# A change to a kernel

A Trainium2 kernel in raw Bass. Each change is traced through the code before it is run; then its result is given, and at the end why.

## The inputs

The reference program's inputs, by name, type and shape:

~~~text
x: float32 [3125, 256]
src: int32 [100000]
dst: int32 [100000]
edge_attr_32: float32 [100000, 32]
edge_type_3: int32 [100000]
L0_gnn_W_layer: float32 [256, 256]
L0_gnn_b_layer: float32 [256]
L0_gnn_w_a1: float32 [1, 256]
L0_gnn_b_a1: float32 [1]
L0_gnn_w_a2: float32 [1, 256]
L0_gnn_b_a2: float32 [1]
L0_ffn_attention_mask: float32 [8, 1, 1, 256]
L0_ffn_wr: float32 [256, 1]
L0_ffn_br: float32 [1]
L0_ffn_w1: float32 [256, 1024]
L0_ffn_b1: float32 [1024]
L0_ffn_w2: float32 [1024, 256]
L0_ffn_b2: float32 [256]
L1_gnn_weights: float32 [3, 3, 256, 256]
L1_gnn_roots: float32 [3, 256, 256]
L1_gnn_biases: float32 [3, 256]
L1_gnn_edge_w: float32 [32, 256]
L1_gnn_edge_b: float32 [256]
L1_ffn_Wr: float32 [256, 8]
L1_ffn_br: float32 [8]
L1_ffn_W1: float32 [8, 256, 512]
L1_ffn_b1: float32 [8, 512]
L1_ffn_W2: float32 [8, 512, 256]
L1_ffn_b2: float32 [8, 256]
L1_ffn_gamma: float32 [256]
L1_ffn_beta: float32 [256]
~~~

## The kernel

This version passes the check below. Parts that the changes do not touch are left out, as marked.

~~~python
import math
from contextlib import ExitStack
import concourse.bass as bass
from concourse import mybir
FP32 = mybir.dt.float32
BF16 = mybir.dt.bfloat16
FP16 = mybir.dt.float16
INT32 = mybir.dt.int32
ALU = mybir.AluOpType
ACT = mybir.ActivationFunctionType
X_AXIS = mybir.AxisListType.X
ds = bass.ds
P = 128
N = 3125
D = 256
NT = -(-N // P)
NP_ = NT * P
# ... lines 18 to 20 left out
R = 3
F_ATTR = 32
LAYERS = 3
EPS = 1e-5
TOPK = max(1, int(0.5 * N)) - 1
NE, FE = 8, 512
HID = 1024
BKT_A, BKT_B = NT, R * NT
def slots_tiles(buckets):
    return -(-((E + buckets * (P - 1)) // P) // 8) * 8
TA, TB = slots_tiles(BKT_A), slots_tiles(BKT_B)
# ... lines 32 to 44 left out
NORM_ORDER = (3, 4, 0, 1, 2)
READY = [-(-((i + 1) * TB // NT) // 4) for i in range(NT)]
HC = D + 2
AC = D + 1
def build(nc, t, out):
    ctx = ExitStack()
    with ctx:
# ... lines 52 to 54 left out
        def S(name):
            if name not in sems:
                sems[name] = ctx.enter_context(nc.semaphore(name))
            return sems[name]
# ... lines 59 to 72 left out
        def due(value):
            return not isinstance(value, int) or value > 0
        class Steps:
            def __init__(self, eng, name):
                self.eng, self.name, self.n = eng, name, 0
            def did(self, ins):
                ins.then_inc(S(self.name), 1)
                self.n += 1
            def settle(self):
                self.eng.wait_ge(S(self.name), self.n)
            def run(self, ins):
                self.did(ins)
                self.settle()
# ... lines 86 to 96 left out
        x_sb = x_mem.rearrange("p (t d) -> p t d", d=D)
        xnt_mem = sb("xnt_mem", [P, NT * D + NT * HC])
        xn_mem = xnt_mem[:, 0:NT * D]
        xn = xn_mem.rearrange("p (t d) -> p t d", d=D)
        xt_mem = xnt_mem[:, NT * D:NT * D + NT * HC]
        acc_mem = sb("acc_mem", [P, (BKT_B + 1) * AC])
        acc = acc_mem.rearrange("p (w c) -> p w c", c=AC)
# ... lines 104 to 112 left out
        def z(lo, n, dt=FP32):
# ... lines 114 to 119 left out
        ident = sb("ident", [P, P])
# ... lines 121 to 125 left out
        vecs = sb("vecs", [P, 4, D])
# ... lines 127 to 160 left out
        banks = ctx.enter_context(nc.psum_tensor("banks", [P, 8 * 512], FP32))[:]
        bank = [banks[:, 512 * k:512 * (k + 1)] for k in range(8)]
# ... lines 163 to 168 left out
        o = 4 * TA
        o += TA
        tx = xn_mem[:, o:o + TA]; o += TA
        winA = xn_mem[0:1, o:o + TA].bitcast(INT32); o += TA
        assert o <= NT * D
# ... lines 174 to 176 left out
        dots = z(1056, 5 * D).rearrange("p (t d) -> p t d", d=D)
        tbl = z(32, 2 * TA).rearrange("p (t c) -> p t c", c=2)
# ... lines 179 to 184 left out
        assert o <= NT * HC
        winhot = z(4240, TA)
        a1t = z(5050, P)
        pay = acc_mem[:, (BKT_A + 1) * AC:(BKT_A + 1) * AC + 32 * HC].rearrange("p (h k c) -> p h k c", h=4, k=8)
        assert (BKT_A + 1) * AC + 32 * HC <= EREC
# ... lines 190 to 192 left out
        stats = small[:, 64:214].rearrange("p (t c) -> p t c", c=6)
        mv_mem = small[:, 214:264]
        mv = mv_mem.rearrange("p (t c) -> p t c", c=2)
# ... lines 196 to 205 stand in the diff
        key_hi, key_lo, sign, flip, above, equal, order, none = (z(2752 + 32 * k, NT) for k in range(8))
        key_i = [z(3008 + 32 * k, NT, INT32) for k in range(2)]
        ycol = z(256, 2 * D).rearrange("p (h d) -> p h d", h=2)
        xt = xt_mem[:, 0:2 * NP_].rearrange("p (k n) -> p k n", k=2)
        tok_w = small[:, 330:355]
# ... lines 211 to 220 left out
        msg = z(2048, 8 * AC).rearrange("p (h k c) -> p h k c", h=2, k=4)
# ... lines 222 to 244 left out
        h_d = dram("h_d", [NP_, HC])
        x_ds = [dram(f"x{k}_d", [NP_, D]) for k in range(2)]
        at_d = dram("at_d", [P, QB * P])
        x2_d = dram("x2_d", [NP_, D])
        baseB_d, baseA_d = dram("baseB_d", [3, EC * BKT_B], BF16), dram("baseA_d", [3, EC * BKT_A], BF16)
        SORT_B = dict(nb=BKT_B, T=TB, cols=5, bodies=EC // 20, key=keyB, base_d=baseB_d, winp=winpB, n=0)
# ... lines 251 to 256 stand in the diff
        def hot_late(g):
            return kringL[:, g % 4, :5 * BKT_B]
        def late_bank(g):
# ... lines 260 to 262 left out
        assert BODIES - SCATTERED_FIRST <= 7
# ... lines 264 to 269 left out
        def _(sp):
            for dst, name in ((src_i, "src"), (dst_i, "dst"), (rel_i, "edge_type_3")):
# ... lines 272 to 274 left out
            sp.dma_start(x_sb[:, 0:NT - 1, :], x_rows).then_inc(S("x_loaded"), 16)
            sp.dma_start(x_sb[0:LAST, NT - 1, :], t["x"][(NT - 1) * P:N, :]).then_inc(S("x_loaded"), 16)
            sp.dma_start(wl, t["W_layer_t"].rearrange("(k p) d -> p k d", p=P)).then_inc(S("att_w_loaded"), 16)
            for k, name in enumerate(("L0_gnn_b_layer", "L0_gnn_w_a1", "L0_gnn_w_a2")):
                sp.dma_start(vecs[:, k, :], t[name].rearrange("(a d) -> a d", a=1).broadcast_to([P, D]))\
                    .then_inc(S("att_w_loaded"), 16)
            for k, name in enumerate(("L0_gnn_b_a1", "L0_gnn_b_a2")):
                sp.dma_start(small[:, 320 + k:321 + k], t[name].rearrange("(a d) -> a d", a=1).broadcast_to([P, 1]))\
# ... lines 283 to 295 left out
            def load_rows(i):
                for h in range(2):
                    if i:
                        sp.wait_ge(S("rankedB"), 4 * i + 2 * h - 2)
                    rows = baseB_d[:, (2 * i + h) * 10 * BKT_B:(2 * i + h + 1) * 10 * BKT_B].rearrange("s (k c) -> s k c", k=2)
                    sp.dma_start(kringL[EP:, 2 * h:2 * h + 2, :5 * BKT_B], rows).then_inc(S(f"row{h}"), 16)
# ... lines 302 to 311 left out
            sp.wait_ge(S("x1_ready"), 1)
# ... lines 313 to 316 left out
            for t0 in range(0, NT, 5):
                sp.wait_ge(S("x2_group"), t0 // 5 + 1)
# ... lines 319 to 364 left out
            def store_state(n):
                sp.wait_ge(S("state_ready"), n + 1)
                t0 = 5 * NORM_ORDER[n]
# ... lines 368 to 416 left out
            for c in range(2):
# ... lines 418 to 424 left out
                sp.dma_start(vecs[:, c, :], t["L1_ffn_b2"][ds(e, 1), :].broadcast_to([P, D])).then_inc(S("moe_w_loaded"), 16)
            for t0 in range(0, NT, 5):
                sp.wait_ge(S("out_ready"), t0 // 5 + 1)
# ... lines 428 to 432 left out
            sp.dma_start(out[(NT - 1) * P:N, :], xn[0:LAST, NT - 1, :]).then_inc(S("out_stored"), 16)
# ... lines 434 to 437 left out
        def _(pool):
            g = nc.gpsimd
            g.memset(x_sb[:, NT - 1, :], 0.0).then_inc(S("x_zeroed"), 1)
# ... lines 441 to 464 left out
            pool.sem_inc(S("fill_ready"), 1)
# ... lines 466 to 490 left out
            for l in range(LAYERS):
# ... lines 492 to 500 left out
                def gather_x(i, quads=TURN):
                    for h in range(quads):
# ... lines 503 to 506 left out
                        pool.sem_inc(S("passed_pool"), 1)
# ... lines 508 to 515 left out
        def _(act):
            a = nc.scalar
            def sqrt_of_var(n):
                if due(n):
                    act.wait_ge(S("var_ready"), n)
                a.activation(sd, sd, ACT.Sqrt).then_inc(S("std_ready"), 1)
# ... lines 522 to 528 left out
            def make_records(i):
# ... lines 530 to 533 left out
                a.activation(rec_[:, :, 0:F_ATTR], attr_in[:, i % 2, :, :], ACT.Copy).then_inc(S("attr_hi"), 1)
                a.activation(rec_[:, :, W_SRC].bitcast(INT32), itemB[:, 0, i * 20:(i + 1) * 20].bitcast(INT32), ACT.Copy)\
                    .then_inc(S("attr_hi"), 1)
                a.activation(rec_[:, :, W_SEG], itemB[:, 1, i * 20:(i + 1) * 20], ACT.Copy).then_inc(S("attr_hi"), 1)
# ... lines 538 to 550 left out
            def put_values(Q, h):
# ... lines 552 to 554 left out
                for k in range(4):
                    c = slice(4 * Q + k, 4 * Q + k + 1)
                    a.activation(lput[:, h, k, 0, :], lone[:, h, k, :], ACT.Copy, scale=dstm[:, c]).then_inc(S("values_put"), 1)
                    a.activation(lput[:, h, k, 1, :], lone[:, h, k, :], ACT.Copy, scale=segp[:, c]).then_inc(S("values_put"), 1)
# ... lines 559 to 563 left out
            def select(o):
                for k in range(8):
# ... lines 566 to 570 left out
                    a.activation(vsel[:, k, :], seg1[:, o % 3, k, :], ACT.Copy, scale=pay[:, o % 4, k, HC - 1:HC])\
                        .then_inc(S("v_ready"), 1)
            def weigh(o):
                act.wait_ge(S("weight_ready"), o + 1)
                for k in range(8):
                    if o:
                        act.wait_ge(S("att_summed"), 8 * (o - 1) + k + 1)
                    a.activation(segw[:, k, :], seg1[:, o % 3, k, :], ACT.Copy, scale=fm[:, o % 2, 64 + k:65 + k])\
                        .then_inc(S("weighted"), 1)
            def keep_turned(o):
# ... lines 581 to 583 left out
                a.activation(onet[:, o % 2, :, :].rearrange("p k s -> p (k s)"), turned_ps, ACT.Copy).then_inc(S("onet_ready"), 1)
# ... lines 585 to 587 left out
            for s_ in range(OCTS + 3):
# ... lines 589 to 593 left out
                    act.wait_ge(S("oneh_ready"), s_ + 1)
                    keep_turned(s_)
                for i in range(SCATTERED_FIRST, BODIES):
                    if s_ == record_step(i):
# ... lines 598 to 609 stand in the diff
                            act.wait_ge(S("tok_done"), n * NT + (c - 1) * 4)
                        act.wait_ge(S("up_done"), n * 56 + c * 8 + j + 1)
                        a.activation(hid_sb[:, h, j, :m], bank[j % 4][:, :m], func, bias=b1_sb[:, j:j + 1])\
# ... lines 613 to 623 stand in the diff
            act.dma_start(vecs[:, 0, :], t["wr_mod"].rearrange("(a d) -> a d", a=1).broadcast_to([P, D]))\
                .then_inc(S("mod_v_loaded"), 16)
            act.dma_start(vecs[:, 1, :], t["L0_ffn_b2"].rearrange("(a d) -> a d", a=1).broadcast_to([P, D]))\
# ... lines 627 to 637 stand in the diff
            act.wait_ge(S("x2_ready"), 1)
            for u in range(4):
                act.wait_ge(S(f"edges_put{u}"), BODIES // 4 * 320)
            for i in range(NT):
# ... lines 642 to 644 left out
            act.wait_ge(S("state_ready"), 5)
            for l in range(LAYERS):
                def copy_attr(Q, h, n):
                    act.wait_ge(S("rec_turned"), Q + 1)
                    if due(Q - TURN + 1):
                        act.wait_ge(S("projected"), Q - TURN + 1)
                    if due(n * 16):
                        act.wait_ge(S(f"at_moved{h}"), n * 16)
                    a.activation(at[:, h, :], bank[4][:, h % 4 * P:(h % 4 + 1) * P], ACT.Copy).then_inc(S("attr_ready"), 1)
                def pack_attr(Q, h, n):
                    act.wait_ge(S(f"fed{h}"), fed_before(l, h) + n * 16 + 16)
                    if due(Q - 1):
                        act.wait_ge(S("rec_turned"), Q - 1)
                    a.activation(attc[:, h % 2, :].rearrange("p (k f) -> p k f", k=4), rec[h][:, :, 0:F_ATTR], ACT.Copy)\
# ... lines 659 to 664 left out
                def flatten(i):
# ... lines 666 to 671 left out
                    for r in range(R):
                        last = a.activation(flat[:, r, :], acc[:, R * i + r, :D], ACT.Copy,
                                            scale=inv[:, R * i + r:R * i + r + 1])
                    last.then_inc(S("flat_ready"), 1)
                def keep_flat_turned(i, b):
# ... lines 677 to 680 left out
                    a.activation(turned[:, b * 512:(b + 1) * 512], bank[7], ACT.Copy).then_inc(S("turn_copied"), 1)
# ... lines 682 to 686 left out
                for Q in range(QB + 6):
# ... lines 688 to 693 left out
                    for i in range(NT):
# ... lines 695 to 697 left out
                            act.wait_ge(S("flat_ready"), l * NT + i + 1)
                            clear_windows(R * i, R)
                        if Q == step_of(i, 3):
# ... lines 701 to 707 stand in the diff
                a.activation(gx, gx, ACT.Exp).then_inc(S("gate_exp_done"), 1)
            gate_exponent(0)
            gate_exponent(1)
            turn_all(1, 0, 10)
            gate_exponent(2)
# ... lines 713 to 719 stand in the diff
            pe.wait_ge(S("const_ready"), 1)
            def count(s):
                nb, cols, n_ = s["nb"], s["cols"], s["n"]
                before = n_ * GROUPS_B
                for half in range(2):
                    n = s["bodies"] // 2
                    def body(i):
                        for k in range(4):
                            q = (i + half * n) * 4 + k
                            pe.wait_ge(S("onehot"), before + q + 1)
                            if half == 0 and isinstance(i, int) and i == 0 and k == 0 and n_ == 1:
                                pe.wait_ge(S("counts_read"), 1)
                            m.matmul(bank[half][:4 * n, :cols * nb], pick[:, ds((i * 4 + k) * -1 + 79, 4 * n)],
                                     hot(s, k, q)[:EP], start=isinstance(i, int) and i * 4 + k == 0,
                                     stop=isinstance(i, int) and i * 4 + k == 4 * n - 1).then_inc(S("counted"), 1)
                    looped(pe, n, body)
                for half in range(2):
                    pe.wait_ge(S("rows_copied"), n_ * 2 + half + 1)
                    G = s["bodies"] * 2
                    for c in range(cols):
                        last = m.transpose(bank[2 + half][:nb, c * G:(c + 1) * G], prod[half][:G, c * nb:(c + 1) * nb],
                                           ident[:G, :G])
                    last.then_inc(S("counts_turned"), 1)
# ... lines 743 to 753 left out
                for k in range(8):
                    last = m.transpose(bank[3][:100, k * nb:(k + 1) * nb] if k * nb + nb <= 512 else
                                       bank[4][:100, (k * nb - 450):(k * nb - 450) + nb],
                                       cum[:nb, k * 100:(k + 1) * 100], ident[:nb, :nb])
                last.then_inc(S("base_turned"), 1)
                pe.wait_ge(S("winge_ready"), n_ + 1)
                for lo in (0, 512):
                    n = min(512, s["T"] - lo)
                    last = m.matmul(bank[5 + lo // 512][:, :n], ones[:nb, :], winge[:nb, lo:lo + n], start=True, stop=True)
                last.then_inc(S("win_summed"), 1)
# ... lines 764 to 798 left out
            def turn_xn(tt):
                if due(tt - 1):
                    pe.wait_ge(S("xn_turn_copied"), tt - 1)
                for k in range(2):
                    last = m.transpose(bank[4 + 3 * (tt % 2)][:, k * P:(k + 1) * P], xn[:, tt, k * P:(k + 1) * P], ident)
                last.then_inc(S("xn_turned"), 1)
            turn_xn(0)
            for tt in range(NT):
# ... lines 807 to 811 left out
                for k in range(2):
                    last = m.matmul(bank[2 + tt % 2][:, :D], xtr[:, tt % 2, k * P:(k + 1) * P], wl[:, k, :],
                                    start=(k == 0), stop=(k == 1))
                last.then_inc(S("h_made"), 1)
# ... lines 816 to 818 left out
            m.transpose(bank[7][0:1, 0:P], gmin[:, 0:1], ident).then_inc(S("head_pe"), 1)
# ... lines 820 to 822 left out
            m.transpose(bank[7][:BKT_A, 0:P], a1, ident).then_inc(S("head_pe"), 1)
            pe.wait_ge(S("head_step"), 3)
            for b in range(2):
                n = min(512, TA - 512 * b)
                last = m.matmul(bank[6 + b][:, :n], a1t[:BKT_A, :], winhot[:BKT_A, 512 * b:512 * b + n], start=True, stop=True)
            last.then_inc(S("head_pe"), 1)
            late_body(7)
            def put_columns(Q, h):
                for k in range(4):
                    pe.wait_ge(S("tiles_hot"), 4 * Q + k + 1)
                    pe.wait_ge(S("values_put"), 8 * Q + 2 * k + 2)
                    for v in range(2):
                        for b in range(2):
                            n = min(512, TA - 512 * b)
                            last = m.matmul(bank[2 * v + b][:, :n], lput[:, h, k, v, :], tone[:, h, k, 512 * b:512 * b + n],
                                            start=Q == 0 and k == 0, stop=Q == EC // 4 - 1 and k == 3)
                    last.then_inc(S("column_put"), 1)
# ... lines 840 to 843 left out
            def turn_v(o, j):
# ... lines 845 to 847 left out
                for k in range(4):
                    last = m.transpose(bank[j][:, k * P:(k + 1) * P], vsel[:, 4 * j + k, :], ident)
                last.then_inc(S("v_turned"), 1)
            def turn_onehot(o):
# ... lines 852 to 854 left out
                for k in range(8):
                    last = m.transpose(turned_ps[:, k * P:(k + 1) * P], seg1[:, o % 3, k, :], ident_b)
                last.then_inc(S("oneh_turned"), 1)
            def look_up(o):
# ... lines 859 to 862 left out
                for k in range(8):
                    last = m.matmul(bank[3][:, 2 * k:2 * k + 2], onet[:, o % 2, k, :], tbl[:, 8 * o + k, :], start=True, stop=True)
                last.then_inc(S("am_ready"), 1)
            def sum_rows(o, k):
                tile = 8 * o + k
                if tile >= 3:
                    pe.wait_ge(S("flushed"), tile - 2)
                pe.wait_ge(S("weighted"), tile + 1)
                m.matmul(bank[4 + tile % 3][:, :AC], segw[:, k, :], pay[:, o % 4, k, :AC], start=True, stop=True)\
                    .then_inc(S("att_summed"), 1)
            pe.wait_ge(S("recI_ready"), 2)
            for s_ in range(OCTS + 3):
# ... lines 875 to 889 left out
                if sums_:
                    for k in range(4, 7):
                        sum_rows(s_ - 2, k)
# ... lines 893 to 905 stand in the diff
                    return
                pe.wait_ge(S("router_ready"), step + 1)
                if step < 8:
                    m.matmul(bank[7][:, 0:15], ones, reached, start=True, stop=True).then_inc(S("router_pe"), 1)
                elif step == 8:
# ... lines 911 to 921 stand in the diff
                            last = m.matmul(bank[j % 4][:, :m_], w1_sb[:, k, j * P:(j + 1) * P], xt[:, k, ds(c * 512, m_)],
                                            start=(k == 0), stop=(k == 1))
                        last.then_inc(S("up_done"), 1)
                def down(c, h, m_):
                    pe.wait_ge(S("hid_ready"), n * 56 + c * 8 + 8)
# ... lines 927 to 940 stand in the diff
                    up(2 * i + 1, 512)
                    down(2 * i, 0, 512)
# ... lines 943 to 951 stand in the diff
                    pe.wait_ge(S("tok_added"), NT)
                def turn(Q):
                    if Q >= 4:
                        pe.wait_ge(S("attr_ready"), Q - 3)
                    pe.wait_ge(S("attr_packed"), Q + 1)
                    m.transpose(bank[4][:, Q % 4 * P:(Q % 4 + 1) * P], attc[:, Q % 2, :], ident).then_inc(S("rec_turned"), 1)
                def project(Q):
# ... lines 959 to 965 left out
                    for k in range(4):
                        rows = slice(32 * k, 32 * k + 32)
                        m.matmul(proj[:, k, :D], one16[rows, :], wb[rows, :], start=True, stop=False)
                    for k in range(4):
                        rows = slice(32 * k, 32 * k + 32)
                        last = m.matmul(proj[:, k, :D], at[rows, h, :], we[rows, :], start=False, stop=True)
                    last.then_inc(S("projected"), 1)
# ... lines 973 to 985 left out
                def turn_window(i, b):
# ... lines 987 to 995 left out
                    for r in (2 * b, 2 * b + 1):
                        rows = flat[:, r, :] if r < R else xw[:, i % 2, :]
                        for c in range(2):
                            last = m.transpose(bank[7][:, (2 * (r % 2) + c) * P:(2 * (r % 2) + c + 1) * P], rows[:, c * P:(c + 1) * P], ident)
                    last.then_inc(S("flat_turned"), 1)
                def apply(i):
# ... lines 1002 to 1005 left out
                    for r in range(8):
                        last = m.matmul(bank[7][:, :D], turned[:, r * P:(r + 1) * P], lw[:, l, r, :], start=(r == 0), stop=(r == 7))
                    last.then_inc(S("applied"), 1)
# ... lines 1009 to 1023 left out
            for tt in range(NT):
                pe.wait_ge(S("xn4_ready"), tt // 5 + 1)
                for k in range(2):
                    last = m.matmul(bank[4 + k][:, 0:1], x_sb[:, tt, k * P:(k + 1) * P], ones[:, 0:1],
                                    start=(tt == 0), stop=(tt == NT - 1))
            last.then_inc(S("rows_summed"), 1)
            pe.wait_ge(S("gate_w_loaded"), 32)
            pe.wait_ge(S("mean_ready"), 1)
            for k in range(2):
                last = m.matmul(bank[6][0:1, 0:NE], small[:, 490 + k:491 + k], wr_sb[:, k, :], start=(k == 0), stop=(k == 1))
            last.then_inc(S("logits_made"), 1)
# ... lines 1035 to 1041 left out
        def _(dve):
# ... lines 1043 to 1065 left out
            dve.sem_inc(S("items_ready"), 1)
            def count(s):
# ... lines 1068 to 1093 left out
                G = s["bodies"] * 2
# ... lines 1095 to 1108 left out
                if n_ == 0:
                    st.run(v.tensor_scalar(weighed, same, col(1), None, ALU.mult))
                    dve.sem_inc(S("order_step"), 1)
# ... lines 1112 to 1115 left out
                    dve.sem_inc(S("order_step"), 1)
# ... lines 1117 to 1139 left out
                dve.sem_inc(S("base_ready"), 1)
                if n_ == 0:
                    st.run(v.tensor_copy(col(15), bank[2][:nb, 2:3]))
                    st.run(v.tensor_scalar(small[:nb, 16:16 + NT], iota[:nb, :NT], float(R), col(15), ALU.mult, ALU.is_equal))
                    dve.sem_inc(S("order_step"), 1)
# ... lines 1145 to 1159 left out
            def rank_A(i):
                for k in range(4):
# ... lines 1162 to 1166 left out
                    v.tensor_reduce(slotg[:, k * 10:(k + 1) * 10],
                                    prod[k % 2][:, :10 * BKT_A].rearrange("p (c b) -> p c b", b=BKT_A),
                                    X_AXIS, ALU.add).then_inc(S("rank_summed"), 1)
# ... lines 1170 to 1220 left out
            def layer_norm(n, dst, done, src=x_sb, stats_made=False, group=NT, then=None, order=None):
                if not stats_made:
                    for tt in range(NT):
                        st.did(v.bn_stats(stats[:, tt, :], src[:, tt, :]))
                    st.settle()
                    for tt in range(NT):
                        st.did(v.bn_aggr(mv[:, tt, :], stats[:, tt, :]))
                st.settle()
                v.tensor_scalar(sd, mv[:, :, 1], EPS, None, ALU.add).then_inc(S("var_ready"), 1)
                if due(n):
                    dve.wait_ge(S("std_ready"), n)
                st.run(v.reciprocal(rs, sd))
                for t0 in (range(0, NT, group) if order is None else [5 * g for g in order]):
                    for tt in range(t0, t0 + group):
                        st.did(v.tensor_scalar(dst[:, tt, :], src[:, tt, :], mv[:, tt, 0:1], rs[:, tt:tt + 1],
                                               ALU.subtract, ALU.mult))
                    st.settle()
                    if then:
                        then(t0)
                    dve.sem_inc(S(done), 1)
# ... lines 1241 to 1261 left out
            for tt in range(NT):
# ... lines 1263 to 1265 left out
                v.tensor_tensor(htab[:, tt, :D], bank[2 + tt % 2][:, :D], vecs[:, 0, :], ALU.add).then_inc(S("h_read"), 1)
# ... lines 1267 to 1276 left out
            dve.sem_inc(S("head_step"), 1)
            dve.wait_ge(S("head_pe"), 1)
            st.run(v.tensor_reduce(gmin[0:1, 1:2], bank[7][0:1, 0:P], X_AXIS, ALU.max))
            dve.sem_inc(S("head_step"), 1)
# ... lines 1281 to 1284 left out
            dve.sem_inc(S("htab_ready"), 1)
            dve.wait_ge(S("head_pe"), 3)
            st.run(v.tensor_copy(a1t[:BKT_A, :], bank[7][:BKT_A, 0:P]))
            dve.sem_inc(S("head_step"), 1)
# ... lines 1289 to 1366 left out
            def logit_less(o):
                am = bank[3][:, 0:16].rearrange("p (k c) -> p k c", c=2)
                v.tensor_tensor(fm[:, o % 2, 48:56], fm[:, o % 2, 40:48], am[:, :, 1], ALU.subtract).then_inc(S("logit_ready"), 1)
# ... lines 1370 to 1373 left out
            def flush_A(o, k, wins):
                tile = 8 * o + k
                dve.wait_ge(S("att_summed"), tile + 1)
                if tile:
                    dve.wait_ge(S("flushed"), tile)
                a_ = acc_mem[:, ds(wins[k % 4], AC)]
                v.scalar_tensor_tensor(a_, a_, fm[:, o % 2, 72 + k:73 + k], bank[4 + tile % 3][:, :AC], ALU.mult, ALU.add)\
                    .then_inc(S("flushed"), 1)
# ... lines 1382 to 1421 left out
            def offsets(Q):
                return nc.values_load_multi_w_load_instructions(
                    winB[0:1, 4 * Q:4 * Q + 4], [mybir.EngineType.DVE], min_val=0, max_val=BKT_B * AC,
                    skip_runtime_bounds_check_because="the windows are clamped to the spare one as they are packed")[1]
            def flush(Q, k, wins, bank_, summed, flushed, off):
                if due(Q * 4 + k):
                    dve.wait_ge(flushed, off + Q * 4 + k)
                if k % 2 == 0:
                    dve.wait_ge(summed, off + Q * 4 + k + 2)
                a_ = acc_mem[:, ds(wins[k], AC)]
                v.tensor_tensor(a_, a_, bank_[:, :AC], ALU.add).then_inc(flushed, 1)
            dve.wait_ge(S("flushed"), TA)
# ... lines 1434 to 1455 stand in the diff
            st.run(v.tensor_scalar(coef[:, 0:1], real, -1.0, 3.0e38, ALU.add, ALU.mult))
            st.run(v.tensor_tensor(tok_w[:, NT - 1:], tok_w[:, NT - 1:], coef[:, 0:1], ALU.add))
            bits = tok_w.bitcast(INT32)
# ... lines 1459 to 1470 left out
            def largest_reached(key, first):
                st.run(v.memset(prefix, 0.0))
                for n, unit in enumerate((4096.0, 256.0, 16.0, 1.0)):
                    st.run(v.tensor_scalar(bounds, iota[:, 1:16], unit, prefix, ALU.mult, ALU.add))
                    st.run(v.tensor_tensor(at_least, key.rearrange("p (a t) -> p a t", a=1).broadcast_to([P, 15, NT]),
                                           bounds.rearrange("p (d a) -> p d a", a=1).broadcast_to([P, 15, NT]), ALU.is_ge))
                    st.run(v.tensor_reduce(reached, at_least, X_AXIS, ALU.add))
                    dve.sem_inc(S("router_ready"), 1)
                    dve.wait_ge(S("router_pe"), first + n + 1)
                    st.run(v.scalar_tensor_tensor(bounds, bank[7][:, 0:15], float(TOPK), ones[:, 0:15], ALU.is_ge, ALU.mult,
                                                  accum_out=digit))
# ... lines 1482 to 1491 left out
            dve.sem_inc(S("router_ready"), 1)
# ... lines 1493 to 1496 left out
            dve.sem_inc(S("router_ready"), 1)
# ... lines 1498 to 1500 left out
            st.run(v.scalar_tensor_tensor(equal, order, prefix, equal, ALU.is_lt, ALU.mult))
            st.run(v.tensor_tensor(above, above, equal, ALU.add))
            st.run(v.tensor_tensor(coef, above, tok_w, ALU.mult))
# ... lines 1504 to 1506 left out
            st.run(v.tensor_tensor(be_r, be_f, wb, ALU.subtract))
            st.run(v.tensor_copy(be_p[0], be_r))
            st.run(v.tensor_tensor(be_p[1], be_r, be_p[0], ALU.subtract))
# ... lines 1510 to 1519 left out
            dve.sem_inc(S("edge_w_ready"), 1)
            for tt in range(NT):
                cf = coef[:, tt:tt + 1]
                y = token_tile(0, tt)
                st.run(v.scalar_tensor_tensor(y, y, cf, xn[:, tt, :], ALU.mult, ALU.add))
                st.run(v.tensor_tensor(x_sb[:, tt, :], x_sb[:, tt, :], y, ALU.add))
                if tt % 5 == 4:
                    dve.sem_inc(S("x2_group"), 1)
# ... lines 1528 to 1534 stand in the diff
            for k in range(4):
                st.run(v.tensor_scalar(winB4[:, :, k], winpB, 7 * k, 127, ALU.logical_shift_right, ALU.bitwise_and))
            st.run(v.tensor_scalar(winB, winB, float(AC), None, ALU.mult))
            for l in range(LAYERS):
# ... lines 1539 to 1545 left out
                def compare(Q):
                    h = Q % TURN
                    dve.wait_ge(S(f"fed{h}"), fed_before(l, h) + Q // TURN * 16 + 16)
                    v.tensor_tensor(oneh[:, Q % 2, :, :], column_numbers.rearrange("p (a s) -> p a s", a=1).broadcast_to([P, 4, P]),
                                    rec[h][:, :, W_SEG:W_SEG + 1].broadcast_to([P, 4, P]), ALU.is_equal)\
# ... lines 1551 to 1560 left out
                def keep_counts(i):
# ... lines 1562 to 1565 left out
                    dve.sem_inc(S("inv_ready"), 1)
                def update(i):
# ... lines 1568 to 1571 left out
                    v.tensor_tensor(biased, bank[7][:, :D], vecs[:, l, :], ALU.add).then_inc(S("biased"), 1)
# ... lines 1573 to 1582 left out
                    at_x, at_mv = (nc.values_load_multi_w_load_instructions(
                        ordp[0:1, 4 * i + k:4 * i + k + 1], [mybir.EngineType.DVE], min_val=0, max_val=(NT - 1) * wide,
                        skip_runtime_bounds_check_because="the order of the windows is a permutation of them")[1][0]
                        for k, wide in ((1, D), (2, 2)))
                    v.tensor_copy(xn_mem[:, ds(at_x, D)], biased).then_inc(S("updated"), 1)
                    st.run(v.bn_stats(stats[:, i, :], biased))
                    st.run(v.bn_aggr(pair, stats[:, i, :]))
# ... lines 1590 to 1606 left out
                        if Q == step_of(i, 8):
                            update(i)
            dve.wait_ge(S("updated"), LAYERS * NT)
            st.run(v.tensor_scalar(xn[:, NT - 1, :], xn[:, NT - 1, :], real, None, ALU.mult))
# ... lines 1611 to 1617 stand in the diff
            st.run(v.tensor_scalar(small[:, 491:492], bank[5][:, 0:1], 1.0 / N, None, ALU.mult))
            dve.sem_inc(S("mean_ready"), 1)
            dve.wait_ge(S("logits_made"), 1)
            G = lambda a_, b_: gate[0:1, a_:b_]
            row8 = iota[0:1, 0:8]
            def softmax(dst, n):
                st.run(v.tensor_reduce(G(60, 61), dst, X_AXIS, ALU.max))
                st.run(v.tensor_scalar(dst, dst, G(60, 61), None, ALU.subtract))
                dve.sem_inc(S("gate_exp"), 1)
                if due(n):
                    dve.wait_ge(S("gate_exp_done"), n)
                st.run(v.tensor_reduce(G(60, 61), dst, X_AXIS, ALU.add))
                st.run(v.reciprocal(G(60, 61), G(60, 61)))
# ... lines 1631 to 1635 left out
            st.run(v.reciprocal(G(16, 24), G(16, 24)))
# ... lines 1637 to 1639 left out
            for c in range(2):
                st.run(v.tensor_reduce(G(48 + c, 49 + c), G(24, 32), X_AXIS, ALU.max))
# ... lines 1642 to 1648 left out
            dve.sem_inc(S("chosen"), 1)
            st.run(v.tensor_tensor(G(40, 41), G(49, 50), G(48, 49), ALU.subtract))
            dve.sem_inc(S("gate_exp"), 1)
            dve.wait_ge(S("gate_exp_done"), 3)
            st.run(v.tensor_scalar(G(41, 42), G(40, 41), 1.0, None, ALU.add))
            st.run(v.reciprocal(G(56, 57), G(41, 42)))
            st.run(v.tensor_tensor(G(57, 58), G(40, 41), G(56, 57), ALU.mult))
            dve.sem_inc(S("top_ready"), 1)
# ... lines 1657 to 1662 left out
            st.run(v.tensor_scalar(vecs[:, 0, :], vecs[:, 0, :], small[:, 494:495], None, ALU.mult))
            st.run(v.scalar_tensor_tensor(vecs[:, 1, :], vecs[:, 1, :], small[:, 495:496], vecs[:, 0, :], ALU.mult, ALU.add))
            dve.sem_inc(S("moe_w_scaled"), 1)
            dve.wait_ge(S("norm_w_loaded"), 32)
            for tt in range(NT):
                st.run(v.tensor_tensor(xn[:, tt, :], xn[:, tt, :], vecs[:, 3, :], ALU.add))
                y = token_tile(1, tt)
                st.run(v.tensor_tensor(x_sb[:, tt, :], x_sb[:, tt, :], y, ALU.add))
                norm_stats(x_sb, tt)
            def scaled(t0):
# ... lines 1673 to 1679 stand in the diff
          "L1_ffn_W2", "L1_ffn_b2", "L1_ffn_gamma", "L1_ffn_beta"]
def laid_out(inputs):
    import numpy as np
    a = {name: np.ascontiguousarray(inputs[name]) for name in INPUTS}
# ... lines 1684 to 1701 left out
~~~

## The check

Each version is built for the chip and then run in the instruction-level simulator with its race detector on. The run must end, and the outputs must be finite and agree with the reference within bounds. A version can fail by a data race, a semaphore race, a deadlock, NaN or inf, wrong values, a read of memory that it has not written, or a refusal by the build. The simulator fills memory that was never written with NaN and refuses most reads of bytes that still belong to an earlier tile. The race detector takes semaphore waits and drains, with what follows from them, as order. Queue order serves between TensorE's matmuls and transposes, except in the row-tile case below; on another engine it does not order a compute instruction's write after an earlier compute instruction's read, whatever the distance. It also counts as data races, when nothing orders them, two engines on one PSUM bank and 32-partition quadrant, reads included; two matmuls from different row tiles of one tiling mode into one bank and quadrant; and two Pool instructions in which different Q7 cores both read or both write the same 16 partitions, the cores being counted from each operand's start partition. A wait on an engine's compute instruction covers its earlier compute instructions. Most reads of SBUF or PSUM bytes last written under another tensor's name are refused, padding included.

## Change 1, to the kernel above

~~~diff
--- before.py
+++ after.py
@@ -196,10 +196,11 @@
         pair = small[:, 502:504]
         sd = small[:, 264:289]
         rs = small[:, 289:314]
-        o = NP_
+        o = 2 * 8 * 512
+        assert o >= NT * AC
         w1_sb = acc_mem[:, o:o + 2 * HID].rearrange("p (k f) -> p k f", k=2); o += 2 * HID
         w2_sb = acc_mem[:, o:o + 8 * D].rearrange("p (j d) -> p j d", d=D); o += 8 * D
-        hid_sb = acc_mem[:, o:o + 2 * 8 * 512].rearrange("p (h j n) -> p h j n", h=2, j=8); o += 2 * 8 * 512
+        hid_sb = acc_mem[:, 0:2 * 8 * 512].rearrange("p (h j n) -> p h j n", h=2, j=8)
         assert o <= EREC
         at_least = z(2336, 15 * NT).rearrange("p (d t) -> p d t", t=NT)
         bounds, reached, digit, prefix = z(2712, 15), z(2728, 15), z(2744, 1), z(2746, 1)
@@ -251,6 +252,7 @@
         SORT_A = dict(nb=BKT_A, T=TA, cols=10, bodies=EC // 40, key=keyA, base_d=baseA_d, winp=winpA, n=1)
         GROUPS_B, GROUPS_A = EC // 5, EC // 10
         BODIES = EC // 20
+        FIRST_ROWS, FIRST_TURNED = 10, 8
         def hot(s, k, q):
             width = s["cols"] * s["nb"]
             return held[:, ds(q * width, width)] if s["n"] else kring[:, k, :width]
@@ -598,12 +600,12 @@
                         make_records(i)
                 if 0 <= s_ - 1 < OCTS:
                     exponents(s_ - 1)
-            def turn_all(n, lo=0, hi=NT):
+            def turn_all(n, lo=0, hi=NT, over=2):
                 for tt in range(lo, hi):
                     act.wait_ge(S("xn_all"), n * NT + tt + 1)
-                    a.activation(xt[:, :, tt * P:(tt + 1) * P], bank[tt % 2][:, :D].rearrange("p (k n) -> p k n", k=2), ACT.Copy)\
+                    a.activation(xt[:, :, tt * P:(tt + 1) * P], bank[tt % over][:, :D].rearrange("p (k n) -> p k n", k=2), ACT.Copy)\
                         .then_inc(S("xt_copied"), 1)
-            def hidden(n, func):
+            def hidden(n, func, split=False):
                 def chunk(c, h, m):
                     for j in range(8):
                         if due((c - 1) * 4):
@@ -613,11 +615,13 @@
                             .then_inc(S("hid_ready"), 1)
                 for h in range(2):
                     chunk(h, h, 512)
+                if split:
+                    turn_all(n, FIRST_TURNED, NT, over=4)
                 with act.Fori(1, 3) as i:
                     for h in range(2):
                         chunk(2 * i + h, h, 512)
                 chunk(6, 0, NP_ - 6 * 512)
-            act.wait_ge(S("x1_ready"), 1)
+            act.wait_ge(S("flushed"), TA)
             act.dma_start(w1_sb, t["L0_ffn_w1"].rearrange("(k p) f -> p k f", p=P)).then_inc(S("mod_w_loaded"), 16)
             act.dma_start(w2_sb, t["L0_ffn_w2"].rearrange("(j p) d -> p j d", p=P)).then_inc(S("mod_w_loaded"), 16)
             act.dma_start(b1_sb, t["b1_mod"]).then_inc(S("mod_w_loaded"), 16)
@@ -627,11 +631,14 @@
                 .then_inc(S("mod_v_loaded"), 16)
             act.dma_start(br_sb, t["L0_ffn_br"].rearrange("(a d) -> a d", a=1).broadcast_to([P, 1]))\
                 .then_inc(S("mod_v_loaded"), 16)
-            sqrt_of_var(2)
-            turn_all(0)
+            act.wait_ge(S("var_ready"), 2)
+            a.activation(sd[:, :FIRST_ROWS], sd[:, :FIRST_ROWS], ACT.Sqrt).then_inc(S("std_ready"), 1)
+            turn_all(0, 0, FIRST_TURNED)
+            act.wait_ge(S("var_ready"), 3)
+            a.activation(sd[:, FIRST_ROWS:], sd[:, FIRST_ROWS:], ACT.Sqrt).then_inc(S("std_ready"), 1)
             act.wait_ge(S("mod_w_loaded"), 48)
-            hidden(0, ACT.Gelu_apprx_tanh)
-            sqrt_of_var(3)
+            hidden(0, ACT.Gelu_apprx_tanh, split=True)
+            sqrt_of_var(4)
             def clear_windows(w, n):
                 a.activation(acc_mem[:, w * AC:(w + n) * AC], zero.broadcast_to([P, n * AC]), ACT.Copy)\
                     .then_inc(S("acc_cleared"), 1)
@@ -701,7 +708,7 @@
                             keep_flat_turned(i, 0)
                         if Q == step_of(i, 5):
                             keep_flat_turned(i, 1)
-            sqrt_of_var(4)
+            sqrt_of_var(5)
             def gate_exponent(n):
                 act.wait_ge(S("gate_exp"), n + 1)
                 gx = gate[0:1, (8, 24, 40)[n]:(16, 32, 41)[n]]
@@ -713,7 +720,7 @@
             turn_all(1, 10, NT)
             act.wait_ge(S("moe_w_loaded"), 128)
             hidden(1, ACT.Gelu)
-            sqrt_of_var(5)
+            sqrt_of_var(6)
         @block.tensor
         def _(pe):
             m = nc.tensor
@@ -893,13 +900,13 @@
                 for g in range(4 * SCATTERED_FIRST, 4 * BODIES):
                     if s_ == late_step(g):
                         rank_late(g)
-            def turn_all(n, ready, rows):
-                for tt in range(NT):
+            def turn_all(n, ready, rows, lo=0, hi=NT, over=2):
+                for tt in range(lo, hi):
                     pe.wait_ge(S(ready), tt // 5 + 1)
-                    if due(tt - 1):
-                        pe.wait_ge(S("xt_copied"), n * NT + tt - 1)
+                    if due(tt + 1 - over) and tt - over >= (FIRST_TURNED if over == 4 else 0):
+                        pe.wait_ge(S("xt_copied"), n * NT + tt + 1 - over)
                     for k in range(2):
-                        last = m.transpose(bank[tt % 2][:, k * P:(k + 1) * P], rows[:, tt, k * P:(k + 1) * P], ident)
+                        last = m.transpose(bank[tt % over][:, k * P:(k + 1) * P], rows[:, tt, k * P:(k + 1) * P], ident)
                     last.then_inc(S("xn_all"), 1)
             def count_reached(step):
                 if step > 9:
@@ -911,11 +918,11 @@
                     m.matmul(bank[7][:, 0:NT], tri, equal, start=True, stop=True)
                     m.matmul(bank[7][:, 32:32 + NT], ones, equal, start=True, stop=True)
                     m.matmul(bank[7][:, 64:65], ones, digit, start=True, stop=True).then_inc(S("router_pe"), 1)
-            def two_products(n, choose=None):
+            def two_products(n, split=False):
                 def up(c, m_):
                     for j in range(8):
-                        if choose and isinstance(c, int) and 0 < 8 * c + j <= 10:
-                            choose(8 * c + j - 1)
+                        if split and isinstance(c, int) and 8 * c + j == 15:
+                            count_reached(0)
                         if due(c * 8 + j - 3):
                             pe.wait_ge(S("hid_ready"), n * 56 + c * 8 + j - 3)
                         for k in range(2):
@@ -927,14 +934,26 @@
                     for q in range(m_ // P):
                         if due(c * 4 + q - 3):
                             pe.wait_ge(S("tok_added"), n * NT + c * 4 + q - 3)
+                        first = split and isinstance(c, int) and c == 0
+                        if first and q == 3:
+                            for step in (7, 8, 9):
+                                count_reached(step)
                         for j in range(8):
+                            if first and q < 3 and j % 4 == 0:
+                                count_reached(1 + 2 * q + j // 4)
                             last = m.matmul(bank[4 + q][:, :D], hid_sb[:, h, j, q * P:(q + 1) * P], w2_sb[:, j, :],
                                             start=(j == 0), stop=(j == 7))
                         last.then_inc(S("tok_done"), 1)
-                pe.wait_ge(S("xt_copied"), n * NT + NT)
+                        if first:
+                            if q == 0:
+                                pe.wait_ge(S("hid_ready"), 16)
+                            lo = FIRST_TURNED + 4 * q
+                            turn_all(n, "xn2_ready", xn, lo, NT if q == 3 else lo + 4, over=4)
+                pe.wait_ge(S("xt_copied"), n * NT + (FIRST_TURNED if split else NT))
                 up(0, 512)
                 up(1, 512)
                 down(0, 0, 512)
+                pe.wait_ge(S("xt_copied"), n * NT + NT)
                 with pe.Fori(1, 3) as i:
                     up(2 * i, 512)
                     down(2 * i - 1, 1, 512)
@@ -943,9 +962,9 @@
                 up(6, NP_ - 6 * 512)
                 down(5, 1, 512)
                 down(6, 0, NP_ - 6 * 512)
-            turn_all(0, "xn2_ready", xn)
+            turn_all(0, "xn2_ready", xn, 0, FIRST_TURNED)
             pe.wait_ge(S("mod_w_loaded"), 48)
-            two_products(0, choose=count_reached)
+            two_products(0, split=True)
             for l in range(LAYERS):
                 if l == 0:
                     pe.wait_ge(S("edge_w_ready"), 1)
@@ -1434,22 +1453,48 @@
             st.run(v.tensor_scalar(rs, acc[:, 0:NT, D], 0.0, None, ALU.is_equal))
             st.run(v.tensor_tensor(rs, rs, acc[:, 0:NT, D], ALU.add))
             st.run(v.reciprocal(rs, rs))
-            for tt in range(NT):
-                st.did(v.scalar_tensor_tensor(x_sb[:, tt, :], acc[:, tt, :D], rs[:, tt:tt + 1], x_sb[:, tt, :],
-                                              ALU.mult, ALU.add))
-            st.settle()
-            dve.sem_inc(S("x1_ready"), 1)
+            def rows_with_attention(lo, hi):
+                for tt in range(lo, hi):
+                    st.did(v.scalar_tensor_tensor(x_sb[:, tt, :], acc[:, tt, :D], rs[:, tt:tt + 1], x_sb[:, tt, :],
+                                                  ALU.mult, ALU.add))
+                st.settle()
+            def rows_stats(lo, hi, made):
+                for tt in range(lo, hi):
+                    st.did(v.bn_stats(stats[:, tt, :], x_sb[:, tt, :]))
+                st.settle()
+                for tt in range(lo, hi):
+                    st.did(v.bn_aggr(mv[:, tt, :], stats[:, tt, :]))
+                st.settle()
+                v.tensor_scalar(sd[:, lo:hi], mv[:, lo:hi, 1], EPS, None, ALU.add).then_inc(S(made), 1)
+            def rows_normed(lo, hi):
+                st.run(v.reciprocal(rs[:, lo:hi], sd[:, lo:hi]))
+                for t0 in range(lo, hi, 5):
+                    for tt in range(t0, t0 + 5):
+                        st.did(v.tensor_scalar(xn[:, tt, :], x_sb[:, tt, :], mv[:, tt, 0:1], rs[:, tt:tt + 1],
+                                               ALU.subtract, ALU.mult))
+                    st.settle()
+                    dve.sem_inc(S("xn2_ready"), 1)
             def token_tile(n, tt):
                 dve.wait_ge(S("tok_done"), n * NT + tt + 1)
                 y = ycol[:, tt % 2, :]
                 v.tensor_tensor(y, bank[4 + tt % 4][:, :D], vecs[:, 1, :], ALU.add).then_inc(S("tok_added"), 1)
                 dve.wait_ge(S("tok_added"), n * NT + tt + 1)
                 return y
-            layer_norm(2, xn, "xn2_ready", group=5)
+            rows_with_attention(0, FIRST_ROWS)
+            rows_stats(0, FIRST_ROWS, "var_ready")
+            dve.wait_ge(S("std_ready"), 2)
+            rows_normed(0, FIRST_ROWS)
+            rows_with_attention(FIRST_ROWS, NT)
+            dve.sem_inc(S("x1_ready"), 1)
+            rows_stats(FIRST_ROWS, NT, "var_ready")
+            dve.wait_ge(S("std_ready"), 3)
+            rows_normed(FIRST_ROWS, NT)
             dve.wait_ge(S("mod_v_loaded"), 48)
             for t0 in range(0, NT, 5):
-                st.run(v.tensor_tensor(dots, xn[:, t0:t0 + 5, :], vecs[:, 0:1, :].broadcast_to([P, 5, D]), ALU.mult))
-                st.run(v.tensor_reduce(tok_w[:, t0:t0 + 5], dots, X_AXIS, ALU.add))
+                for tt in range(t0, t0 + 5):
+                    st.did(v.scalar_tensor_tensor(dots[:, tt - t0, :], xn[:, tt, :], 1.0, vecs[:, 0, :], ALU.mult, ALU.mult,
+                                                  accum_out=tok_w[:, tt:tt + 1]))
+                st.settle()
             st.did(v.tensor_scalar(real, iota_col, float(LAST), None, ALU.is_lt))
             st.run(v.tensor_scalar(tok_w, tok_w, br_sb, 0.0, ALU.add, ALU.add))
             st.run(v.tensor_scalar(tok_w[:, NT - 1:], tok_w[:, NT - 1:], real, None, ALU.mult))
@@ -1528,7 +1573,7 @@
                 norm_stats(x_sb, tt)
             st.settle()
             dve.sem_inc(S("x2_ready"), 1)
-            layer_norm(3, xn, "state_ready", stats_made=True, group=5, order=NORM_ORDER)
+            layer_norm(4, xn, "state_ready", stats_made=True, group=5, order=NORM_ORDER)
             st.did(v.memset(msg[:, :, :, D:AC], 1.0))
             for u in range(4):
                 dve.wait_ge(S(f"edges_put{u}"), BODIES // 4 * 320)
@@ -1611,7 +1656,7 @@
             norm_stats(xn, NT - 1)
             st.settle()
             dve.sem_inc(S("x3_ready"), 1)
-            layer_norm(4, x_sb, "xn4_ready", src=xn, stats_made=True, group=5)
+            layer_norm(5, x_sb, "xn4_ready", src=xn, stats_made=True, group=5)
             dve.wait_ge(S("gate_w_loaded"), 32)
             dve.wait_ge(S("rows_summed"), 1)
             st.did(v.tensor_scalar(small[:, 490:491], bank[4][:, 0:1], 1.0 / N, None, ALU.mult))
@@ -1673,7 +1718,7 @@
                 xx = x_sb[:, t0:t0 + 5, :]
                 st.run(v.tensor_tensor(xx, xx, vecs[:, 2:3, :].broadcast_to([P, 5, D]), ALU.mult))
                 st.run(v.tensor_tensor(xn[:, t0:t0 + 5, :], xn[:, t0:t0 + 5, :], xx, ALU.add))
-            layer_norm(5, x_sb, "out_ready", src=x_sb, stats_made=True, group=5, then=scaled)
+            layer_norm(6, x_sb, "out_ready", src=x_sb, stats_made=True, group=5, then=scaled)
 INPUTS = ["x", "src", "dst", "edge_attr_32", "edge_type_3", "L0_gnn_b_layer", "L0_gnn_w_a1", "L0_gnn_b_a1",
           "L0_gnn_w_a2", "L0_gnn_b_a2", "L0_ffn_br", "L0_ffn_w1", "L0_ffn_w2", "L0_ffn_b2", "L1_gnn_weights",
           "L1_gnn_roots", "L1_gnn_biases", "L1_gnn_edge_w", "L1_gnn_edge_b", "L1_ffn_Wr", "L1_ffn_br", "L1_ffn_W1",
~~~

### Trace

1. Hunks in order.
- hid_sb moves to acc_mem[0:8192], w1_sb to 8192..10240, w2_sb to 10240..12288.
- New constants FIRST_ROWS=10 and FIRST_TURNED=8.
- ACT `turn_all` gets `over` (banks tt%over), and `hidden` gets `split`.
- The ACT gate of the weight loads becomes flushed>=TA instead of x1_ready.
- The ACT sqrt of sd is split at column 10, and later numbers move to 4, 5, 6.
- PE `turn_all` gets lo, hi, over; router steps and transposes of tiles 8..24 move into `up(1)` and `down(0)`; the xt_copied waits are split.
- DVE: attention add, stats and norm go in two row parts; the dots become `scalar_tensor_tensor` with `accum_out` into tok_w; layer_norm numbers become 4, 5, 6.

2. Layout. NT=25, AC=257, so NT*AC=6425 <= 8192 and the new assert holds. The end is 12288 where the old layout ended at 3200+2048+2048+8192=15488, so `assert o <= EREC` is weaker than before. All views stay slices of acc_mem, so no other tensor's name enters.

3. Weight loads start earlier. Do they hit live bytes? The A windows with the spare end at 26*257=6682, below 8192. `pay` covers 6682..14938 and does overlap w1_sb and w2_sb. PE reads pay in `sum_rows`, which increments att_summed, and `flush_A` waits for `att_summed >= tile+1` before incrementing flushed. At flushed=TA every such read is complete. The ACT read of pay in `select` feeds vsel through v_ready, then the transposes and the logits, all upstream of the weights that `sum_rows` uses. The wait lines of `turn_v` and `look_up` are left out. DVE work older than the last flush is covered by the wait on flushed. The vecs rows 0 and 1 served the head; between flushed and x1 the printed DVE lines read only acc, rs, x_sb, stats, mv and sd. Closed on printed lines.

4. hid_sb over the A windows. Can ACT write hid 0..8192 while DVE still reads acc rows 10..24 (2570..6425)? ACT order: turn_all(0,0,8), `act.wait_ge(S("var_ready"), 3)`, sqrt, mod_w_loaded, then `hidden`. The third var_ready increment sits on the `tensor_scalar` in rows_stats(10,25), which follows `rows_with_attention(FIRST_ROWS, NT)` and its settle. The acc reads are finished before any hid write. The wait on var_ready closes it. Pay's 6682..8192 is closed by step 3.

5. DVE parts. rows_with_attention(0,10) reads rs[0:10] and settles; rows_stats settles after bn_stats and after bn_aggr; sd[:,0:10] is written with var_ready=2. ACT takes the root, std_ready=2, DVE waits for it, and the reciprocal writes rs[:,0:10], whose earlier readers are settled. Does this destroy the softmax reciprocals needed by rows 10..24? Those are in rs[:,10:25], untouched until the second reciprocal, which comes after the second settle. var_ready=3 and std_ready=3 repeat the pattern on sd[:,10:25]. All 25 rows of xn are written, giving xn2_ready=2, then 5. x1_ready now comes after the second add, still after every acc read and x_sb add, so SP's wait keeps its meaning.

6. Numbering. One former norm gave one var_ready and one std_ready; now it gives two, at 2 and 3. The ACT calls are sqrt_of_var(4), (5), (6) and the DVE calls are layer_norm(4), (5), (6). Each side has a single incrementing engine, and its increments all sit on compute instructions, so no semaphore race appears.

7. Dots. `scalar_tensor_tensor(..., 1.0, vecs[:,0,:], mult, mult, accum_out=tok_w[:, tt:tt+1])` computes xn*1*w and sums. The form matches the digit count, where `accum_out` must be a sum over the free dimension to count reached bounds. The five writes to dots are disjoint and settled before the next group reuses them. All operands are SBUF fp32. The summation order may differ by rounding, which could flip a token only at a near tie of the threshold; this stays a small numeric risk.

8. PE first part. turn_all(0,...,0,8): tile 7 needs xn2_ready 2, which exists after rows 0..9. over=2: tt=2 waits xt_copied 1, tt=7 waits 6. This is the old count. `xt_copied >= 8` precedes up(0), so banks 0 and 1 are read out; up(0) and up(1) read xt columns 0..1023, tiles 0..7 exactly. At n=1 over=2 gives `due(tt-1) and tt-2>=0`, the same waits as before.

9. Router steps. Step 0 comes at 8c+j=15. In down(0): q=0 does steps 1 and 2, q=1 steps 3 and 4, q=2 steps 5 and 6, q=3 steps 7, 8 and 9. Does a bank 7 matmul disturb the open group? Those groups are in banks 4, 5, 6, and the Trainium skill's PSUM page says a first matmul clears bits only over its own bank, so no. The q=3 product uses bank 7: step 9 makes PE wait for router_ready 10. DVE increments it eight times in the two searches, then at two printed `sem_inc` lines; the last follows left-out lines 1493 to 1496, where the step 8 counts would be read. As the old code also put step 9 before any `down` into bank 7, the guard has the same place relative to that write. Closed.

10. Transposes inside down(0). After q=0, hid_ready 16 means ACT has read all of up(1) in banks 0..3. Tiles 8..11 go to banks 0..3 with no copy wait (tt-4<8). Tile 12 goes to bank 0 and waits xt_copied 9, so tile 8 is copied. q=1 takes 12..15, q=2 takes 16..19, q=3 takes 20..24; tile 24 waits 21, copying tile 20 from bank 0. Total 25. `xt_copied >= 25` then stands before the loop, whose up(2) reuses bank 0 and reads tiles 8..11. ACT uses the same tt%4. Its xt writes begin at column 1024, disjoint from columns in use.

11. Deadlock search. DVE needs std_ready 3; ACT gives it after turning tiles 0..7, which need only rows 0..9. PE at step 0 waits for DVE's router; DVE needs mod_v_loaded, issued by ACT beforehand. ACT chunk(1) waits up_done 16, released after step 0. PE's hid_ready 16 needs only chunks 0 and 1. ACT's turn_all(8..24) waits xn_all, supplied after q=0. In down(0) `due(q-3)` is false for q=0..3, so PE never waits for tok_added while DVE is in the router. down(1) waits tok_added 1, after the router has ended. ACT chunk(2) waits tok_done 4, given by down(0), before hid half 0 is overwritten. No cycle.

12. Later use. For n=1 hid covers windows 0..31 and w1/w2 about 31..47. The expert rows are loaded by runtime index e, which needs the gate, after all updates; the exact SP wait is left out. Flatten's reads of acc reach ACT again through flat_ready, PE, the updates and the later norm. For layer 0, ACT waits x2_ready, after all tok_done, before clearing windows over hid and weights.

13. Forecast. No fault is found in the printed lines. The riskiest new access is hid_sb over acc rows still to be added, closed by `act.wait_ge(S("var_ready"), 3)`; next is the weight load over pay, closed by flushed>=TA. The remaining risk is in left-out lines and the reordered dot sum. The version should pass.

Verdict before the run: it passes the check (chance of passing: 87 in 100).

### Result

The version passed the check.

## Why change 1 passed

A near version failed with a data race:

~~~text
PsumBankConflict: PSUM bank conflict (core 0): PE WRITE(banks) and the earlier Activation READ(banks) both use PSUM bank 0, partitions 0-31, and nothing orders them: the earlier instruction is Activation instruction #5828 and engine PE is only synchronized with Activation instructions through #5826.
Prior Instruction I-23728 : ACT Activation wait:S[xn_all]>=50 out=[dt.float32@xnt_mem_set+9472:[[12850, 128], [3200, 2], [1, 128]]] in=[dt.float32@banks_set:[[4096, 128], [1, 256]], 0, 1, 0] func=ActivationFunctionType.Copy  update:S[xt_copied]++1
[cut]
~~~

From that version to this one (the hunks that bear on the fault; 5 others are left out):

~~~diff
--- before.py
+++ after.py
@@ -918,8 +919,8 @@
                     m.matmul(bank[7][:, 32:32 + NT], ones, equal, start=True, stop=True)
                     m.matmul(bank[7][:, 64:65], ones, digit, start=True, stop=True).then_inc(S("router_pe"), 1)
-            def two_products(n):
+            def two_products(n, split=False):
                 def up(c, m_):
                     for j in range(8):
-                        if isinstance(c, int) and 8 * c + j == 15:
+                        if split and isinstance(c, int) and 8 * c + j == 15:
                             count_reached(0)
                         if due(c * 8 + j - 3):
@@ -949,5 +950,5 @@
                             lo = FIRST_TURNED + 4 * q
                             turn_all(n, "xn2_ready", xn, lo, NT if q == 3 else lo + 4, over=4)
-                pe.wait_ge(S("xt_copied"), n * NT + FIRST_TURNED)
+                pe.wait_ge(S("xt_copied"), n * NT + (FIRST_TURNED if split else NT))
                 up(0, 512)
                 up(1, 512)
~~~

The easiest place to break is reuse of PSUM banks 0 and 1 by the up product after the transposes. In the second product (n=1) all 25 tiles pass through `bank[tt % over]` with `over=2`. PE's last wait in `turn_all` is `n * NT + tt + 1 - over` = 25+24+1-2 = 48, which covers only tile 22's copy. Tile 24 also used bank 0, and `up(0, 512)` writes bank 0 at j=0.

The line that holds is `pe.wait_ge(S("xt_copied"), n * NT + (FIRST_TURNED if split else NT))`: 50 for n=1, 8 for n=0, where only tiles 0..7 are turned first.

The near version waited for `n * NT + FIRST_TURNED` = 33, already met. Its message names the ACT copy with `xn_all>=50`, output offset 9472 = 6400+24*128, tile 24, reading bank 0 as #5828. PE was ordered only through #5826, tile 22. The PE write is likely `up(0)`'s first matmul; the message prints no PE instruction.

The rule is in the check's text and in the Trainium skill's PSUM page: two engines on one bank and quadrant must be ordered, reads included. Other effects of the missing `split` at n=1, such as `count_reached(0)` being issued again there, are not shown by the message.

On a chip. No chip run of this version is shown, and a pass in the simulator leaves that open.

The trace in hindsight. The forecast was right. Steps 4, 10 and 11 carry it: the hid_sb overlay, the bank reuse in `down(0)`, and the absence of a cycle. Step 8 stopped short: it checked 8 for n=0 and only the waits inside `turn_all` for n=1, never the wait of 50 before `up(0)`, where the near version raced. Steps 3, 9 and 12 leaned partly on left-out lines: `turn_v` and `look_up`, the reads of the step 8 counts, and the expert weight loads. The pass settles these doubts and step 7's rounding doubt for the simulator run only.

To carry over. When a helper used for two passes gets a smaller wait for one of them, recompute that wait for each pass against the last copy out of every PSUM bank the next matmul writes; transposes alternating over two banks leave the last two copies uncovered by their own waits.
